# Startup and tail rework of the hand-synchronised tower kernel: output grouping, PE warm-up, first-tile split, half-width first and last contractions, last fold and last output row

A Trainium2 kernel in raw Bass, reviewed for correctness before it was run.

## The reference

~~~python
import numpy as np
import jax
import jax.numpy as jnp
def _softmax(x, axis=-1):
    return jax.nn.softmax(x, axis=axis)
def _gelu(x):
    return jax.nn.gelu(x, approximate=True)
def _silu(x):
    return jax.nn.silu(x)
def _sigmoid(x):
    return jax.nn.sigmoid(x)
def _layernorm(x, axis=-1, eps=1e-05):
    m = jnp.mean(x, axis=axis, keepdims=True)
    v = jnp.var(x, axis=axis, keepdims=True)
    return (x - m) / jnp.sqrt(v + eps)
def _scatter_add(tgt, idx, src, axis=0):
    return tgt.at[idx].add(src)
def _segment_sum(src, seg, n):
    return jax.ops.segment_sum(src, seg, n)
kernel_name = 'mk_dlrm_tower_d1_rec_r8_18cb6b'
def setup_inputs(seed: int=0):
    np.random.seed(seed)
    _w = jnp.asarray
    def _rec_inputs():
        import jax
        import jax.numpy as jnp
        _tk = jax.random.key(seed)
        dense_ctx = jax.random.normal(jax.random.fold_in(_tk, 190), (2048, 16), jnp.float32)
        ids = jnp.stack([jax.random.randint(jax.random.fold_in(_tk, 200 + f), (2048,), 0, v, jnp.int32) for f, v in enumerate([125000, 12500, 1000, 1000, 12500, 1250, 125000, 12500, 1000, 1250, 1250, 1000, 1250, 1250, 1250, 125000, 1000, 125000, 1250, 12500, 12500, 1000, 1000, 12500, 125000, 12500, 1250, 1250, 1000, 125000, 1000, 12500])], axis=1)
        tbl_0 = 0.05 * jax.random.normal(jax.random.fold_in(_tk, 500 + 0), (125000, 16), jnp.float32)
        tbl_1 = 0.05 * jax.random.normal(jax.random.fold_in(_tk, 500 + 1), (12500, 16), jnp.float32)
        tbl_2 = 0.05 * jax.random.normal(jax.random.fold_in(_tk, 500 + 2), (1000, 16), jnp.float32)
        tbl_3 = 0.05 * jax.random.normal(jax.random.fold_in(_tk, 500 + 3), (1000, 16), jnp.float32)
        tbl_4 = 0.05 * jax.random.normal(jax.random.fold_in(_tk, 500 + 4), (12500, 16), jnp.float32)
        tbl_5 = 0.05 * jax.random.normal(jax.random.fold_in(_tk, 500 + 5), (1250, 16), jnp.float32)
        tbl_6 = 0.05 * jax.random.normal(jax.random.fold_in(_tk, 500 + 6), (125000, 16), jnp.float32)
        tbl_7 = 0.05 * jax.random.normal(jax.random.fold_in(_tk, 500 + 7), (12500, 16), jnp.float32)
        tbl_8 = 0.05 * jax.random.normal(jax.random.fold_in(_tk, 500 + 8), (1000, 16), jnp.float32)
        tbl_9 = 0.05 * jax.random.normal(jax.random.fold_in(_tk, 500 + 9), (1250, 16), jnp.float32)
        tbl_10 = 0.05 * jax.random.normal(jax.random.fold_in(_tk, 500 + 10), (1250, 16), jnp.float32)
        tbl_11 = 0.05 * jax.random.normal(jax.random.fold_in(_tk, 500 + 11), (1000, 16), jnp.float32)
        tbl_12 = 0.05 * jax.random.normal(jax.random.fold_in(_tk, 500 + 12), (1250, 16), jnp.float32)
        tbl_13 = 0.05 * jax.random.normal(jax.random.fold_in(_tk, 500 + 13), (1250, 16), jnp.float32)
        tbl_14 = 0.05 * jax.random.normal(jax.random.fold_in(_tk, 500 + 14), (1250, 16), jnp.float32)
        tbl_15 = 0.05 * jax.random.normal(jax.random.fold_in(_tk, 500 + 15), (125000, 16), jnp.float32)
        tbl_16 = 0.05 * jax.random.normal(jax.random.fold_in(_tk, 500 + 16), (1000, 16), jnp.float32)
        tbl_17 = 0.05 * jax.random.normal(jax.random.fold_in(_tk, 500 + 17), (125000, 16), jnp.float32)
        tbl_18 = 0.05 * jax.random.normal(jax.random.fold_in(_tk, 500 + 18), (1250, 16), jnp.float32)
        tbl_19 = 0.05 * jax.random.normal(jax.random.fold_in(_tk, 500 + 19), (12500, 16), jnp.float32)
        tbl_20 = 0.05 * jax.random.normal(jax.random.fold_in(_tk, 500 + 20), (12500, 16), jnp.float32)
        tbl_21 = 0.05 * jax.random.normal(jax.random.fold_in(_tk, 500 + 21), (1000, 16), jnp.float32)
        tbl_22 = 0.05 * jax.random.normal(jax.random.fold_in(_tk, 500 + 22), (1000, 16), jnp.float32)
        tbl_23 = 0.05 * jax.random.normal(jax.random.fold_in(_tk, 500 + 23), (12500, 16), jnp.float32)
        tbl_24 = 0.05 * jax.random.normal(jax.random.fold_in(_tk, 500 + 24), (125000, 16), jnp.float32)
        tbl_25 = 0.05 * jax.random.normal(jax.random.fold_in(_tk, 500 + 25), (12500, 16), jnp.float32)
        tbl_26 = 0.05 * jax.random.normal(jax.random.fold_in(_tk, 500 + 26), (1250, 16), jnp.float32)
        tbl_27 = 0.05 * jax.random.normal(jax.random.fold_in(_tk, 500 + 27), (1250, 16), jnp.float32)
        tbl_28 = 0.05 * jax.random.normal(jax.random.fold_in(_tk, 500 + 28), (1000, 16), jnp.float32)
        tbl_29 = 0.05 * jax.random.normal(jax.random.fold_in(_tk, 500 + 29), (125000, 16), jnp.float32)
        tbl_30 = 0.05 * jax.random.normal(jax.random.fold_in(_tk, 500 + 30), (1000, 16), jnp.float32)
        tbl_31 = 0.05 * jax.random.normal(jax.random.fold_in(_tk, 500 + 31), (12500, 16), jnp.float32)
        _rk = jax.random.fold_in(_tk, 7)
        W_top1 = 0.0693375 * jax.random.normal(jax.random.fold_in(_tk, 801), (208, 512), jnp.float32)
        W_top2 = 0.0441942 * jax.random.normal(jax.random.fold_in(_tk, 802), (512, 256), jnp.float32)
        W_top3 = 0.0625 * jax.random.normal(jax.random.fold_in(_tk, 803), (256, 1), jnp.float32)
        b_top1 = jnp.zeros((512,), jnp.float32)
        b_top2 = jnp.zeros((256,), jnp.float32)
        return (dense_ctx, ids, tbl_0, tbl_1, tbl_2, tbl_3, tbl_4, tbl_5, tbl_6, tbl_7, tbl_8, tbl_9, tbl_10, tbl_11, tbl_12, tbl_13, tbl_14, tbl_15, tbl_16, tbl_17, tbl_18, tbl_19, tbl_20, tbl_21, tbl_22, tbl_23, tbl_24, tbl_25, tbl_26, tbl_27, tbl_28, tbl_29, tbl_30, tbl_31, W_top1, b_top1, W_top2, b_top2, W_top3)
    dense_ctx, ids, tbl_0, tbl_1, tbl_2, tbl_3, tbl_4, tbl_5, tbl_6, tbl_7, tbl_8, tbl_9, tbl_10, tbl_11, tbl_12, tbl_13, tbl_14, tbl_15, tbl_16, tbl_17, tbl_18, tbl_19, tbl_20, tbl_21, tbl_22, tbl_23, tbl_24, tbl_25, tbl_26, tbl_27, tbl_28, tbl_29, tbl_30, tbl_31, W_top1, b_top1, W_top2, b_top2, W_top3 = _rec_inputs()
    def _L0_rec_setup():
        import jax, jax.numpy as jnp
        import numpy as np
        B, M, D = (2048, 32, 16)
        LAYERS = [64, 64, 64]
        key = jax.random.key(seed)
        ks = jax.random.split(key, 4)
        inp = {'embeddings': jax.random.normal(ks[0], (B, M, D), dtype=jnp.float32)}
        hk_1 = M
        for i, hk in enumerate(LAYERS):
            scale = (2.0 / (M * hk_1 + hk)) ** 0.5
            inp[f'W{i}'] = jax.random.normal(ks[i + 1], (M, hk_1, hk), dtype=jnp.float32) * scale
            hk_1 = hk
        return inp
    _L0_rec_all = _L0_rec_setup()
    _L0_rec_in = {k: v for k, v in _L0_rec_all.items() if k in ('W0', 'W1', 'W2')}
    del _L0_rec_all
    return {'dense_ctx': dense_ctx, 'ids': ids, 'tbl_0': tbl_0, 'tbl_1': tbl_1, 'tbl_2': tbl_2, 'tbl_3': tbl_3, 'tbl_4': tbl_4, 'tbl_5': tbl_5, 'tbl_6': tbl_6, 'tbl_7': tbl_7, 'tbl_8': tbl_8, 'tbl_9': tbl_9, 'tbl_10': tbl_10, 'tbl_11': tbl_11, 'tbl_12': tbl_12, 'tbl_13': tbl_13, 'tbl_14': tbl_14, 'tbl_15': tbl_15, 'tbl_16': tbl_16, 'tbl_17': tbl_17, 'tbl_18': tbl_18, 'tbl_19': tbl_19, 'tbl_20': tbl_20, 'tbl_21': tbl_21, 'tbl_22': tbl_22, 'tbl_23': tbl_23, 'tbl_24': tbl_24, 'tbl_25': tbl_25, 'tbl_26': tbl_26, 'tbl_27': tbl_27, 'tbl_28': tbl_28, 'tbl_29': tbl_29, 'tbl_30': tbl_30, 'tbl_31': tbl_31, 'W_top1': W_top1, 'b_top1': b_top1, 'W_top2': W_top2, 'b_top2': b_top2, 'W_top3': W_top3, 'L0_rec_W0': _L0_rec_in['W0'], 'L0_rec_W1': _L0_rec_in['W1'], 'L0_rec_W2': _L0_rec_in['W2']}
def reference(dense_ctx, ids, tbl_0, tbl_1, tbl_2, tbl_3, tbl_4, tbl_5, tbl_6, tbl_7, tbl_8, tbl_9, tbl_10, tbl_11, tbl_12, tbl_13, tbl_14, tbl_15, tbl_16, tbl_17, tbl_18, tbl_19, tbl_20, tbl_21, tbl_22, tbl_23, tbl_24, tbl_25, tbl_26, tbl_27, tbl_28, tbl_29, tbl_30, tbl_31, W_top1, b_top1, W_top2, b_top2, W_top3, L0_rec_W0, L0_rec_W1, L0_rec_W2):
    import jax
    import jax.numpy as jnp
    def _L0_rec_ref(embeddings, W0, W1, W2):
        import jax, jax.numpy as jnp
        import numpy as np
        B, M, D = (2048, 32, 16)
        LAYERS = [64, 64, 64]
        x0 = embeddings
        xk = x0
        outs = []
        for W in (W0, W1, W2):
            xk = jax.nn.relu(jnp.einsum('bmd,bhd,mhk->bkd', x0, xk, W))
            outs.append(jnp.sum(xk, axis=2))
        return jnp.concatenate(outs, axis=1)
    e = jnp.stack([tbl_0[ids[:, 0]], tbl_1[ids[:, 1]], tbl_2[ids[:, 2]], tbl_3[ids[:, 3]], tbl_4[ids[:, 4]], tbl_5[ids[:, 5]], tbl_6[ids[:, 6]], tbl_7[ids[:, 7]], tbl_8[ids[:, 8]], tbl_9[ids[:, 9]], tbl_10[ids[:, 10]], tbl_11[ids[:, 11]], tbl_12[ids[:, 12]], tbl_13[ids[:, 13]], tbl_14[ids[:, 14]], tbl_15[ids[:, 15]], tbl_16[ids[:, 16]], tbl_17[ids[:, 17]], tbl_18[ids[:, 18]], tbl_19[ids[:, 19]], tbl_20[ids[:, 20]], tbl_21[ids[:, 21]], tbl_22[ids[:, 22]], tbl_23[ids[:, 23]], tbl_24[ids[:, 24]], tbl_25[ids[:, 25]], tbl_26[ids[:, 26]], tbl_27[ids[:, 27]], tbl_28[ids[:, 28]], tbl_29[ids[:, 29]], tbl_30[ids[:, 30]], tbl_31[ids[:, 31]]], axis=1)
    z = _L0_rec_ref(e, L0_rec_W0, L0_rec_W1, L0_rec_W2)
    z = z.reshape(z.shape[0], -1)
    h = jnp.concatenate([z, dense_ctx], axis=1)
    h = jnp.maximum(h @ W_top1 + b_top1, 0.0)
    h = jnp.maximum(h @ W_top2 + b_top2, 0.0)
    y = h @ W_top3
    return y
_drawn_inputs = setup_inputs
def setup_inputs(seed=0):
    import zlib
    import numpy as np
    out = dict(_drawn_inputs(seed))
    spreads = {'b_top1': (0.0, 2.0), 'b_top2': (0.0, 0.8)}
    factors = {'tbl_0': 8.0,
     'tbl_1': 8.0,
     'tbl_2': 8.0,
     'tbl_3': 8.0,
     'tbl_4': 8.0,
     'tbl_5': 8.0,
     'tbl_6': 8.0,
     'tbl_7': 8.0,
     'tbl_8': 8.0,
     'tbl_9': 8.0,
     'tbl_10': 8.0,
     'tbl_11': 8.0,
     'tbl_12': 8.0,
     'tbl_13': 8.0,
     'tbl_14': 8.0,
     'tbl_15': 8.0,
     'tbl_16': 8.0,
     'tbl_17': 8.0,
     'tbl_18': 8.0,
     'tbl_19': 8.0,
     'tbl_20': 8.0,
     'tbl_21': 8.0,
     'tbl_22': 8.0,
     'tbl_23': 8.0,
     'tbl_24': 8.0,
     'tbl_25': 8.0,
     'tbl_26': 8.0,
     'tbl_27': 8.0,
     'tbl_28': 8.0,
     'tbl_29': 8.0,
     'tbl_30': 8.0,
     'tbl_31': 8.0,
     'L0_rec_W0': 3.395,
     'L0_rec_W1': 8.0,
     'L0_rec_W2': 8.0,
     'dense_ctx': 7.29}
    for name, (base, spread) in spreads.items():
        noise = np.random.default_rng([zlib.crc32(name.encode()), seed]).standard_normal(out[name].shape)
        drawn = base * np.exp(spread * noise) if base else spread * noise
        out[name] = jnp.asarray(drawn.astype(out[name].dtype))
    for name, factor in factors.items():
        out[name] = (out[name] * factor).astype(out[name].dtype)
    return out
~~~

## The kernel before

This version passed the check below.

~~~python
from contextlib import ExitStack
import concourse.bass as bass
import numpy as np
from concourse import mybir
FP32 = mybir.dt.float32
F32R = mybir.dt.float32r
I32 = mybir.dt.int32
U32 = mybir.dt.uint32
ACT = mybir.ActivationFunctionType
ALU = mybir.AluOpType
AXIS = mybir.AxisListType
B, M, D, K = 2048, 32, 16, 64
NB = 128
BT = B // NB
BLK = 512
BLOCKS = B * D // BLK
PAIRS = BLOCKS // 2
H1, H2, ND = 512, 256, 16
ST = 5
GT = 4
UNITS = BLOCKS * GT
OFF = 6
LAST = UNITS + OFF
KEPT = 10
PARTS = [(1, 32, 96), (0, 0, 32), (0, 96, 128)]
BUFS = {1: 3, 2: 2}
TURN_AT = (0, 0)
SUMS_AT = {(1, 0): 0, (1, 3): 1, (2, 2): 2, (3, 1): 3, (4, 0): 4}
L0_AT = {(3, 0): 0, (3, 2): 1, (4, 1): 2, (4, 3): 3, (5, 1): 4}
PIECES = 9
GROUPS = [(0, 4), (4, 4), (8, 4), (12, 2), (14, 1), (15, 1)]
LAST_GROUP = len(GROUPS) - 1
def pieces_at():
    at = {}
    for g, (first, tiles) in enumerate(GROUPS[:-1]):
        start = 16 * (first + tiles - 1) + 31
        for q in range(PIECES):
            if g < 3:
                at[start + 8 * (q // 2) + 2 * (q % 2), 2] = (g, q)
            elif g == 3:
                at[start + 2 + 2 * q, 2] = (g, q)
            else:
                at[start + 3 + q // 3, 1 + q % 3] = (g, q)
    return at
PIECES_AT = pieces_at()
def next_pair(n):
    return (n // 8 + 1, n % 8) if n // 8 + 1 < PAIRS else (None, None)
def tower(nc, dense_t, ids, tables, w_top1, b_top1, w_top2, b_top2, w_top3, w0_pairs, w0_all, w1, w2,
          sel_sums, identity, x0_rows, out):
    with ExitStack() as ctx:
        def sb(name, shape, dt=FP32):
            return ctx.enter_context(nc.sbuf_tensor(name, shape, dt))
        def pb(name, shape):
            return ctx.enter_context(nc.psum_tensor(name, shape, FP32))
        def sem(name):
            return ctx.enter_context(nc.semaphore(name))
        ident_r = sb("ident_r", [128, 128], F32R)
        sums = sb("sums", [128, ST, 128], F32R)
        u = sb("u", [128, ST, K])
        wk = {1: sb("w1s", [128, 16, K]), 2: sb("w2s", [128, 16, K])}
        wt_a = sb("wt_a", [128, H1])
        wt_b = sb("wt_b", [K + ND + 1, H1])
        wt2 = sb("wt2", [128, H1 // 128, H2])
        wt3 = sb("wt3", [128, H2 // 128])
        bt2 = sb("bt2", [128, H2 // 128])
        idx = sb("idx", [128, BT, M], I32)
        emb = [sb(f"emb{i}", [128, M, D]) for i in range(2)]
        parts = sb("parts", [128, D, 2, M], F32R)
        x0 = [sb(f"x0_{i}", [128, BLK], F32R) for i in range(2)]
        sq = [sb(f"sq{i}", [128, 2, BLK]) for i in range(2)]
        prod = {l: sb(f"prod{l}", [128, BUFS[l], GT, BLK]) for l in (1, 2)}
        kept = sb("kept", [128, KEPT, GT, BLK])
        zin = sb("zin", [128, 6, BLK])
        x3f = sb("x3f", [128, 4, BLK])
        x3 = x3f[0:K, :, :]
        fields = x3f[96:128, 0:2, :]
        z12 = sb("z12", [128, 2, 4 * NB])
        z3d = sb("z3d", [K + ND + 1, 2, 4 * NB])
        h1 = sb("h1", [128, H1 // 128, 4 * NB])
        h2 = sb("h2", [128, H2 // 128, 4 * NB])
        y = sb("y", [128, BT])
        flat = prod[1][:, :, :, :].rearrange("p a b n -> p (a b n)")
        pairs_in = flat[:, 0:2 * ST * K].rearrange("p (a t k) -> p a t k", a=2, t=ST)
        at = 2 * ST * K
        all_in = flat[0:M, at:at + 2 * M * K].rearrange("p (m k) -> p m k", k=K)
        at += 2 * M * K
        wsum = flat[0:M, at:at + K]
        at += K
        ident = flat[:, at:at + 128]
        flat = prod[2][:, :, :, :].rearrange("p a b n -> p (a b n)")
        sums_raw = flat[:, 0:ST * 128].rearrange("p (t c) -> p t c", c=128)
        twice = flat[:, ST * 128:ST * 128 + ST * K].rearrange("p (t k) -> p t k", k=K)
        xp = {1: pb("xp1", [128, BLK]), 2: pb("xp2", [128, BLK])}
        accs = pb("accs", [128, 2, BLK])
        acc0 = pb("acc0", [128, BLK])
        wide = pb("wide", [128, 2, BLK])
        exch = pb("exch", [128, BLK])
        s_ids0 = sem("ids_first_loaded")
        s_ids = sem("ids_loaded")
        s_const = sem("consts_loaded")
        s_w0 = sem("w0_loaded")
        s_w12 = sem("w12_loaded")
        s_wtop = sem("wtop_loaded")
        s_gather = [sem(f"gathered{i}") for i in range(2)]
        s_sel = sem("selectors_ready")
        s_dense = [sem(f"dense_loaded{i}") for i in range(2)]
        s_wadd = sem("w0_added")
        s_u = sem("u_ready")
        s_high = sem("high_ready")
        s_low = sem("low_ready")
        s_wide = sem("wide_ready")
        s_took = sem("wide_taken")
        s_l0 = sem("l0_tile_done")
        s_stored = sem("fields_stored")
        s_kept = [sem(f"rows_kept{i}") for i in range(KEPT)]
        s_prod = {1: sem("prod1_ready"), 2: sem("prod2_ready")}
        s_done = {1: sem("unit1_done"), 2: sem("unit2_done")}
        s_x = {1: sem("x1_ready"), 2: sem("x2_ready")}
        s_xz = {1: sem("x1_taken"), 2: sem("x2_taken"), 3: sem("x3_taken")}
        s_zp = sem("z12_pair_added")
        s_zt = sem("z12_folding")
        s_z12 = sem("z12_ready")
        s_z3p = sem("z3_pair_added")
        s_z3t = sem("z3_folding")
        s_z3 = sem("z3_ready")
        s_ev = sem("event_ready")
        s_taken = sem("event_taken")
        s_out = sem("out_stored")
        block = ctx.enter_context(nc.Block())
        @block.sync
        def _(sp):
            sp.dma_start(idx[:, 0, :], ids[0:NB, :]).then_inc(s_ids0, 16)
            sp.dma_start(ident, identity).then_inc(s_const, 16)
            sp.dma_start(sums_raw, sel_sums).then_inc(s_const, 16)
            sp.dma_start(idx[:, 1:BT, :], ids[NB:B, :].rearrange("(t p) f -> p t f", p=NB)).then_inc(s_ids, 16)
            for l, w in ((1, w1), (2, w2)):
                for lo, r in ((0, 0), (32, 1), (64, 1), (96, 0)):
                    sp.dma_start(wk[l][lo:lo + 32, :, :],
                                 w.rearrange("(r t) h k -> r h t k", r=2)[r, lo % 64:lo % 64 + 32])\
                        .then_inc(s_w12, 16)
            sp.dma_start(wt_a[:, :], w_top1[0:2 * K, :]).then_inc(s_wtop, 16)
            sp.dma_start(wt_b[0:K + ND, :], w_top1[2 * K:3 * K + ND, :]).then_inc(s_wtop, 16)
            sp.dma_start(wt_b[K + ND:K + ND + 1, :], b_top1.rearrange("(a n) -> a n", a=1)).then_inc(s_wtop, 16)
            sp.dma_start(wt2[:, :, :], w_top2.rearrange("(k p) n -> p k n", p=128)).then_inc(s_wtop, 16)
            sp.dma_start(wt3[:, :], w_top3.rearrange("(k p) n -> p (k n)", p=128),
                         allow_slow_non_contiguous=True).then_inc(s_wtop, 16)
            sp.dma_start(bt2[:, :], b_top2.rearrange("(k p) -> p k", p=128),
                         allow_slow_non_contiguous=True).then_inc(s_wtop, 16)
            def store_fields(p):
                sp.wait_ge(s_took, 6 * p + 2)
                sp.dma_start(x0_rows[p].rearrange("j m n -> m j n"), fields).then_inc(s_stored, 16)
            def keep_rows(n):
                s, g = n // 4, n % 4
                if n >= KEPT:
                    sp.wait_ge(s_prod[2], n - KEPT + 1)
                for r, lo, hi in PARTS:
                    row = 16 * r + GT * g
                    sp.dma_start(
                        kept[lo:hi, n % KEPT, :, :].rearrange("p a n -> p (a n)"),
                        x0_rows[s // 2, s % 2:s % 2 + 1, row:row + GT, :].rearrange("j m n -> j (m n)")
                        .to_broadcast([hi - lo, GT * BLK])).then_inc(s_kept[n % KEPT], 16)
            def store_y(g):
                first, tiles = GROUPS[g]
                sp.wait_ge(s_taken, 7 * g + (7 if g < LAST_GROUP else 4))
                sp.dma_start(out.rearrange("(t p) one -> p (t one)", p=NB)[:, first:first + tiles],
                             y[:, first:first + tiles], allow_slow_non_contiguous=True).then_inc(s_out, 16)
            store_fields(0)
            for n in range(UNITS):
                if n == 8 or (n % 8 == 6 and 6 < n and n // 8 + 1 < PAIRS):
                    store_fields((n + 2) // 8)
                if n % 8 == 0:
                    sp.wait_ge(s_stored, 16 * (n // 8 + 1))
                keep_rows(n)
            for g in range(len(GROUPS)):
                store_y(g)
            sp.wait_ge(s_out, 16 * len(GROUPS))
        @block.gpsimd
        def _(pool):
            def gather(t, lo, hi):
                if lo == 0 and t >= 2:
                    pool.wait_ge(s_high, t - 1)
                    pool.wait_ge(s_low, t - 1)
                for m in range(lo, hi):
                    pool.indirect_dma_start(
                        emb[t % 2][:, m, :], None, tables[m],
                        bass.IndirectOffsetOnAxis(ap=idx[:, t, m:m + 1].bitcast(U32), axis=0)
                    ).then_inc(s_gather[t % 2], 16)
            def z12_pair(pair):
                a = 2 * (pair % 3)
                pool.wait_ge(s_xz[1], 2 * pair + 2)
                pool.wait_ge(s_xz[2], 2 * pair + 2)
                pool.tensor_tensor(zin[:, a, :], zin[:, a, :], zin[:, a + 1, :], ALU.add).then_inc(s_zp, 1)
            def z12_fold(t):
                a, b = 2 * (2 * t % 3), 2 * ((2 * t + 1) % 3)
                pool.wait_ge(s_zp, 2 * t + 2)
                pool.tensor_tensor(zin[:, a, :], zin[:, a, :], zin[:, b, :], ALU.add).then_inc(s_zt, 1)
                pool.wait_ge(s_zt, 2 * t + 1)
                pool.tensor_tensor(zin[:, a, 0:2 * NB], zin[:, a, 0:2 * NB], zin[:, a, 2 * NB:4 * NB],
                                   ALU.add).then_inc(s_zt, 1)
                pool.wait_ge(s_zt, 2 * t + 2)
                g = [i for i, (first, tiles) in enumerate(GROUPS) if first <= t < first + tiles][0]
                c = (t - GROUPS[g][0]) * NB
                if g >= 2:
                    pool.wait_ge(s_ev, 7 * (g - 2) + 4)
                pool.tensor_tensor(z12[:, g % 2, c:c + NB], zin[:, a, 0:NB], zin[:, a, NB:2 * NB],
                                   ALU.add).then_inc(s_z12, 1)
            def z3_pair(pair):
                a = 2 * (pair % 2)
                pool.wait_ge(s_xz[3], 2 * pair + 2)
                pool.tensor_tensor(x3[:, a, :], x3[:, a, :], x3[:, a + 1, :], ALU.add).then_inc(s_z3p, 1)
            def z3_fold(t):
                pool.wait_ge(s_z3p, 2 * t + 2)
                pool.tensor_tensor(x3[:, 0, :], x3[:, 0, :], x3[:, 2, :], ALU.add).then_inc(s_z3t, 1)
                pool.wait_ge(s_z3t, 2 * t + 1)
                pool.tensor_tensor(x3[:, 0, 0:2 * NB], x3[:, 0, 0:2 * NB], x3[:, 0, 2 * NB:4 * NB],
                                   ALU.add).then_inc(s_z3t, 1)
                pool.wait_ge(s_z3t, 2 * t + 2)
                g = [i for i, (first, tiles) in enumerate(GROUPS) if first <= t < first + tiles][0]
                c = (t - GROUPS[g][0]) * NB
                if g >= 2:
                    pool.wait_ge(s_ev, 7 * (g - 2) + 4)
                pool.tensor_tensor(z3d[0:K, g % 2, c:c + NB], x3[:, 0, 0:NB], x3[:, 0, NB:2 * NB],
                                   ALU.add).then_inc(s_z3, 1)
            pool.wait_ge(s_ids0, 16)
            gather(0, 0, M)
            pool.wait_ge(s_ids, 16)
            gather(1, 0, M)
            for s in range(BLOCKS + 1):
                t, quarter = (s + 2) // 4, (s + 2) % 4
                if t + 2 < BT:
                    if s == 0:
                        gather(2, 0, M // 2)
                    gather(t + 2, quarter * M // 4, (quarter + 1) * M // 4)
                if s < BLOCKS and s % 2:
                    z12_pair(s // 2)
                if s < BLOCKS and s % 4 == 3:
                    z12_fold(s // 4)
                if s > 0 and (s - 1) % 2:
                    z3_pair((s - 1) // 2)
                if s > 0 and (s - 1) % 4 == 3:
                    z3_fold((s - 1) // 4)
        @block.scalar
        def _(act):
            act.dma_start(pairs_in, w0_pairs).then_inc(s_w0, 16)
            act.dma_start(all_in, w0_all).then_inc(s_w0, 16)
            def load_dense(g):
                first, tiles = GROUPS[g]
                if g >= 2:
                    act.wait_ge(s_ev, 7 * (g - 2) + 4)
                act.dma_start(z3d[K:K + ND + 1, g % 2, 0:tiles * NB],
                              dense_t[:, first * NB:(first + tiles) * NB]).then_inc(s_dense[g % 2], 16)
            def split_high(t):
                act.wait_ge(s_gather[t % 2], 16 * M * (t // 2 + 1))
                nc.scalar.copy(parts[:, :, 0, :], emb[t % 2][:, :, :].rearrange("p m d -> p d m"))\
                    .then_inc(s_high, 1)
            def take_x0(p):
                act.wait_ge(s_wide, 6 * p + 1)
                nc.scalar.copy(x0[p % 2][:, :], wide[:, 0, :]).then_inc(s_took, 1)
            def square(p, t):
                k = ST * p + t
                if k >= 2:
                    act.wait_ge(s_l0, k - 1)
                act.wait_ge(s_wide, 6 * p + 2 + t)
                if t == 0:
                    if p:
                        act.wait_ge(s_stored, 16 * p)
                    nc.scalar.copy(fields, wide[0:M, :, :])
                nc.scalar.activation(sq[k % 2][:, :, :], wide[:, :, :], ACT.Square).then_inc(s_took, 1)
            def take_x1(s):
                j = s % 2
                act.wait_ge(s_l0, ST * (s // 2 + 1))
                if s:
                    act.wait_ge(s_prod[1], 4 * s)
                src = acc0[64 * j:64 * j + 64, :]
                nc.scalar.activation(xp[1][0:64, :], src, ACT.Relu)
                nc.scalar.activation(xp[1][64:128, :], src, ACT.Relu).then_inc(s_x[1], 1)
                if s >= 6:
                    act.wait_ge(s_z12, (s - 6) // 4 + 1)
                nc.scalar.activation(zin[0:64, s % 6, :], src, ACT.Relu).then_inc(s_xz[1], 1)
            def take_x2(s):
                act.wait_ge(s_done[1], 4 * s + 4)
                if s:
                    act.wait_ge(s_prod[2], 4 * s)
                src = accs[0:64, s % 2, :]
                nc.scalar.activation(xp[2][0:64, :], src, ACT.Relu)
                nc.scalar.activation(xp[2][64:128, :], src, ACT.Relu).then_inc(s_x[2], 1)
                if s >= 6:
                    act.wait_ge(s_z12, (s - 6) // 4 + 1)
                nc.scalar.activation(zin[64:128, s % 6, :], src, ACT.Relu).then_inc(s_xz[2], 1)
            def take_x3(s):
                act.wait_ge(s_done[2], 4 * s + 4)
                if s >= 4:
                    act.wait_ge(s_z3, s // 4)
                nc.scalar.activation(x3[:, s % 4, :], accs[64:128, s % 2, :], ACT.Relu).then_inc(s_xz[3], 1)
            def take_event(g, e):
                first, tiles = GROUPS[g]
                n = tiles * NB
                act.wait_ge(s_ev, 7 * g + e + 1)
                if e < 4:
                    nc.scalar.activation(h1[:, e, 0:n], exch[:, 0:n], ACT.Relu).then_inc(s_taken, 1)
                elif e < 6:
                    nc.scalar.activation(h2[:, e - 4, 0:n], exch[:, 0:n], ACT.Relu,
                                         bias=bt2[:, e - 4:e - 3]).then_inc(s_taken, 1)
                else:
                    nc.scalar.copy(y[:, first:first + tiles], exch[:, 0:tiles]).then_inc(s_taken, 1)
                if e == 3 and g + 2 < len(GROUPS):
                    load_dense(g + 2)
            def take_last(e):
                act.wait_ge(s_ev, 7 * LAST_GROUP + e + 1)
                if e == 0:
                    nc.scalar.activation(h1[:, :, 0:NB], exch[:, :].rearrange("p (c n) -> p c n", n=NB),
                                         ACT.Relu).then_inc(s_taken, 1)
                elif e < 3:
                    nc.scalar.activation(h2[:, e - 1, 0:NB], wide[:, e - 1, 0:NB], ACT.Relu,
                                         bias=bt2[:, e - 1:e]).then_inc(s_taken, 1)
                else:
                    nc.scalar.copy(y[:, BT - 1:BT], exch[:, 0:1]).then_inc(s_taken, 1)
            load_dense(0)
            load_dense(1)
            split_high(0)
            take_x0(0)
            for t in range(ST):
                square(0, t)
            take_x1(0)
            act.wait_ge(s_wtop, 16 * 6)
            for n in range(LAST):
                p, o = next_pair(n)
                for i in range(GT):
                    if n % 16 == 4 and i == 1 and n // 16 + 1 < BT:
                        split_high(n // 16 + 1)
                    if n % 4 == (OFF - 1) % 4 and i == 0 and 0 <= n - OFF + 1 < UNITS:
                        take_x2((n - OFF + 1) // 4)
                    if n % 4 == (OFF + 4) % 4 and i == 0 and n >= OFF + 4:
                        take_x3((n - OFF - 4) // 4)
                    if p and (o, i) == TURN_AT:
                        take_x0(p)
                    if p and (o, i) in SUMS_AT:
                        square(p, SUMS_AT[o, i])
                    if n % 4 == 2 and i == 0 and n + 2 < UNITS:
                        take_x1((n + 2) // 4)
                    if (n, i) in PIECES_AT:
                        g, q = PIECES_AT[n, i]
                        if q < 4 or q == 8:
                            take_event(g, min(q, 6))
                        elif q % 2:
                            take_event(g, 4 + (q - 4) // 2)
            take_x3(BLOCKS - 1)
            for e in range(4):
                take_last(e)
        @block.vector
        def _(dve):
            dve.wait_ge(s_const, 16 * 2)
            nc.vector.tensor_copy(sums[:, :, :], sums_raw).then_inc(s_sel, 1)
            nc.vector.tensor_copy(ident_r[:, :], ident).then_inc(s_sel, 1)
            dve.wait_ge(s_w0, 16 * 2)
            nc.vector.tensor_tensor(twice, pairs_in[:, 0, :, :], pairs_in[:, 1, :, :], ALU.add)\
                .then_inc(s_wadd, 1)
            nc.vector.tensor_reduce(wsum, all_in.rearrange("p m k -> p k m"), AXIS.X, ALU.add).then_inc(s_wadd, 1)
            dve.wait_ge(s_wadd, 2)
            nc.vector.tensor_scalar(u[:, :, :], twice, 0.5, None, ALU.mult).then_inc(s_wadd, 1)
            dve.wait_ge(s_wadd, 3)
            nc.vector.scalar_tensor_tensor(u[0:M, 0, :], wsum, -0.5, twice[0:M, 0, :], ALU.mult, ALU.add)\
                .then_inc(s_u, 1)
            def split_low(t):
                dve.wait_ge(s_high, t + 1)
                nc.vector.tensor_tensor(parts[:, :, 1, :], emb[t % 2][:, :, :].rearrange("p m d -> p d m"),
                                        parts[:, :, 0, :].bitcast(FP32), ALU.subtract).then_inc(s_low, 1)
            def products(layer, q):
                if q % 4 == 0:
                    dve.wait_ge(s_x[layer], q // 4 + 1)
                if layer == 1:
                    dve.wait_ge(s_kept[q % KEPT], 48 * (q // KEPT + 1))
                if q >= BUFS[layer]:
                    dve.wait_ge(s_done[layer], q - BUFS[layer] + 1)
                nc.vector.tensor_tensor(prod[layer][:, q % BUFS[layer], :, :], kept[:, q % KEPT, :, :],
                                        xp[layer][:, :].unsqueeze(1).to_broadcast([128, GT, BLK]),
                                        ALU.mult).then_inc(s_prod[layer], 1)
            split_low(0)
            for n in range(LAST):
                if n < UNITS:
                    products(1, n)
                if n >= OFF:
                    products(2, n - OFF)
                if n % 16 == 6 and n // 16 + 1 < BT:
                    split_low(n // 16 + 1)
        @block.tensor
        def _(pe):
            mm = nc.tensor.matmul
            def turn(p):
                if p % 2 == 0:
                    pe.wait_ge(s_low, p // 2 + 1)
                if p:
                    pe.wait_ge(s_took, 6 * p)
                for i in range(4):
                    d = 8 * (p % 2) + 2 * i
                    last = mm(wide[:, 0, i * NB:(i + 1) * NB],
                              parts[:, d:d + 2, :, :].rearrange("p j a m -> p (j a m)"), ident_r[:, :],
                              start=True, stop=True)
                last.then_inc(s_wide, 1)
            def sum_fields(p, t):
                pe.wait_ge(s_took, 6 * p + 1 + t)
                for j in range(2):
                    last = mm(wide[:, j, :], sums[64 * j:64 * j + 64, t, :], x0[p % 2][64 * j:64 * j + 64, :],
                              start=True, stop=True)
                last.then_inc(s_wide, 1)
            def l0_tile(p, t):
                k = ST * p + t
                pe.wait_ge(s_took, 6 * p + 2 + t)
                if t == 0 and p:
                    pe.wait_ge(s_xz[1], 2 * p)
                for j in range(2):
                    last = mm(acc0[64 * j:64 * j + 64, :], u[:, t, :], sq[k % 2][:, j, :],
                              start=t == 0, stop=t == ST - 1)
                last.then_inc(s_l0, 1)
            def contract(layer, q, i):
                t = GT * (q % 4) + i
                s = q // 4
                if i == 0:
                    pe.wait_ge(s_prod[layer], q + 1)
                if t == 0 and s >= 2:
                    pe.wait_ge(s_xz[layer + 1], s - 1)
                last = mm(accs[64 * (layer - 1):64 * layer, s % 2, :], wk[layer][:, t, :],
                          prod[layer][:, q % BUFS[layer], i, :], start=t == 0, stop=t == 15)
                if i == GT - 1:
                    last.then_inc(s_done[layer], 1)
            def h1_rows(g, q, at):
                n = GROUPS[g][1] * NB
                for src, w in ((z12[:, g % 2, 0:n], wt_a), (z3d[:, g % 2, 0:n], wt_b)):
                    for c in range(2):
                        col = 128 * q + 64 * c
                        last = mm(exch[64 * c:64 * c + 64, at:at + n], w[:, col:col + 64], src,
                                  start=w is wt_a, stop=w is wt_b)
                return last
            def h2_rows(g, j, bank, steps):
                n = GROUPS[g][1] * NB
                for k in steps:
                    for c in range(2):
                        col = 128 * j + 64 * c
                        last = mm(bank[64 * c:64 * c + 64, 0:n], wt2[:, k, col:col + 64], h1[:, k, 0:n],
                                  start=k == 0, stop=k == 3)
                return last
            def y_rows(g):
                for t in range(GROUPS[g][1]):
                    for k in range(2):
                        for c in range(2):
                            b = t * NB + 64 * c
                            last = mm(exch[64 * c:64 * c + 64, t:t + 1], h2[:, k, b:b + 64],
                                      wt3[:, k:k + 1], start=k == 0, stop=k == 1)
                return last
            def sums_ready(g):
                first, tiles = GROUPS[g]
                pe.wait_ge(s_dense[g % 2], 16 * (g // 2 + 1))
                pe.wait_ge(s_z12, first + tiles)
                pe.wait_ge(s_z3, first + tiles)
            def piece(g, q):
                if q < 4 or q % 2 == 0:
                    e = 7 * g + (q if q < 4 else q // 2 + 2)
                    if e:
                        pe.wait_ge(s_taken, e)
                if q == 0:
                    sums_ready(g)
                if q < 4:
                    h1_rows(g, q, 0).then_inc(s_ev, 1)
                elif q < 8:
                    last = h2_rows(g, (q - 4) // 2, exch, (0, 1) if q % 2 == 0 else (2, 3))
                    if q % 2:
                        last.then_inc(s_ev, 1)
                else:
                    y_rows(g).then_inc(s_ev, 1)
            pe.wait_ge(s_sel, 2)
            turn(0)
            pe.wait_ge(s_u, 1)
            for t in range(ST):
                sum_fields(0, t)
                if t:
                    l0_tile(0, t - 1)
            l0_tile(0, ST - 1)
            pe.wait_ge(s_w12, 16 * 8)
            pe.wait_ge(s_wtop, 16 * 6)
            for n in range(LAST):
                p, o = next_pair(n)
                for i in range(GT):
                    if n < UNITS:
                        contract(1, n, i)
                    if n >= OFF:
                        contract(2, n - OFF, i)
                    if p and (o, i) == TURN_AT:
                        turn(p)
                    if p and (o, i) in SUMS_AT:
                        sum_fields(p, SUMS_AT[o, i])
                    if p and (o, i) in L0_AT:
                        l0_tile(p, L0_AT[o, i])
                    if (n, i) in PIECES_AT:
                        piece(*PIECES_AT[n, i])
            g = LAST_GROUP
            pe.wait_ge(s_taken, 7 * g)
            sums_ready(g)
            for q in range(4):
                last = h1_rows(g, q, q * NB)
            last.then_inc(s_ev, 1)
            pe.wait_ge(s_taken, 7 * g + 1)
            for j in range(2):
                h2_rows(g, j, wide[:, j, :], range(4)).then_inc(s_ev, 1)
            pe.wait_ge(s_taken, 7 * g + 3)
            y_rows(g).then_inc(s_ev, 1)
def kernel(**inputs):
    import numpy as _np
    import concourse.bacc as _bacc
    from concourse import mybir as _mybir
    from concourse.bass_utils import run_bass_kernel_spmd as _run
    nc = _bacc.Bacc("TRN2", target_bir_lowering=False, num_devices=1)
    arrays = {}
    def dram(name, a):
        a = _np.ascontiguousarray(a)
        arrays[f"in_{name}"] = a
        return nc.dram_tensor(f"in_{name}", a.shape, _mybir.dt.from_np(a.dtype), kind="ExternalInput").ap()
    args = {n: dram(n, inputs[n]) for n in inputs if n not in ("dense_ctx", "L0_rec_W0")}
    p = _np.arange(128)[:, None, None]
    t = _np.arange(ST)[None, :, None]
    q = _np.arange(128)[None, None, :]
    shift = 4 * t + q // M
    sel_sums = (((p % M == q % M) | (p % M == (q % M + shift) % M)) & (shift <= M // 2)).astype(_np.float32)
    w0 = _np.asarray(inputs["L0_rec_W0"])
    w0_pairs = _np.zeros((128, 2, ST, K), _np.float32)
    for s in range(M // 2 + 1):
        for a in range(M):
            row, tile = s % 4 * M + a, s // 4
            w0_pairs[row, 0, tile] = w0[a, (a + s) % M]
            if s < M // 2:
                w0_pairs[row, 1, tile] = w0[(a + s) % M, a]
    w0_all = _np.concatenate([w0, w0.transpose(1, 0, 2)], axis=1)
    dense_t = _np.concatenate([_np.asarray(inputs["dense_ctx"]).T, _np.ones((1, B), _np.float32)])
    x0_rows = nc.dram_tensor("x0_rows", (PAIRS, 2, M, BLK), FP32, kind="Internal").ap()
    out = nc.dram_tensor("out_0", (B, 1), FP32, kind="ExternalOutput").ap()
    tower(nc, dram("dense_t", dense_t), args["ids"], [args[f"tbl_{f}"] for f in range(M)],
          args["W_top1"], args["b_top1"], args["W_top2"], args["b_top2"], args["W_top3"],
          dram("w0_pairs", w0_pairs), dram("w0_all", w0_all), args["L0_rec_W1"], args["L0_rec_W2"],
          dram("sel_sums", sel_sums),
          dram("identity", _np.eye(128, dtype=_np.float32)), x0_rows, out)
    r = _run(nc, [arrays], core_ids=[0])
    return r.results[0]["out_0"]
~~~

## The change

The steady loop stays as it is; the change shortens the time before it and after it. At the start, filler matmuls keep the tensor engine active, the first embedding tile is split in two halves so the first transposes begin earlier, and the vector engine shares the first field copy. The first layer-1 block and the last layer-2 block are contracted into both partition halves of a bank, so each relu handles half as many columns. At the end, tiles 12 to 14 form one group that runs inside the loop, the last layer-3 fold is divided between Pool and the vector engine, and the last 128 outputs come out as one contiguous row.

~~~diff
--- before.py
+++ after.py
@@ -27,23 +27,24 @@
 TURN_AT = (0, 0)
 SUMS_AT = {(1, 0): 0, (1, 3): 1, (2, 2): 2, (3, 1): 3, (4, 0): 4}
 L0_AT = {(3, 0): 0, (3, 2): 1, (4, 1): 2, (4, 3): 3, (5, 1): 4}
 PIECES = 9
-GROUPS = [(0, 4), (4, 4), (8, 4), (12, 2), (14, 1), (15, 1)]
+GROUPS = [(0, 4), (4, 4), (8, 4), (12, 3), (15, 1)]
 LAST_GROUP = len(GROUPS) - 1
 def pieces_at():
     at = {}
     for g, (first, tiles) in enumerate(GROUPS[:-1]):
         start = 16 * (first + tiles - 1) + 31
         for q in range(PIECES):
             if g < 3:
                 at[start + 8 * (q // 2) + 2 * (q % 2), 2] = (g, q)
-            elif g == 3:
-                at[start + 2 + 2 * q, 2] = (g, q)
             else:
-                at[start + 3 + q // 3, 1 + q % 3] = (g, q)
+                at[start - 7 + q, 2] = (g, q)
     return at
 PIECES_AT = pieces_at()
+HALF = BLK // 2
+def halved(layer, s):
+    return (layer, s) in ((1, 0), (2, BLOCKS - 1))
 def next_pair(n):
     return (n // 8 + 1, n % 8) if n // 8 + 1 < PAIRS else (None, None)
 def tower(nc, dense_t, ids, tables, w_top1, b_top1, w_top2, b_top2, w_top3, w0_pairs, w0_all, w1, w2,
           sel_sums, identity, x0_rows, out):
@@ -78,8 +79,10 @@
         z3d = sb("z3d", [K + ND + 1, 2, 4 * NB])
         h1 = sb("h1", [128, H1 // 128, 4 * NB])
         h2 = sb("h2", [128, H2 // 128, 4 * NB])
         y = sb("y", [128, BT])
+        y_last = sb("y_last", [1, NB])
+        mark = sb("mark", [1, 1])
         flat = prod[1][:, :, :, :].rearrange("p a b n -> p (a b n)")
         pairs_in = flat[:, 0:2 * ST * K].rearrange("p (a t k) -> p a t k", a=2, t=ST)
         at = 2 * ST * K
         all_in = flat[0:M, at:at + 2 * M * K].rearrange("p (m k) -> p m k", k=K)
@@ -109,8 +112,13 @@
         s_high = sem("high_ready")
         s_low = sem("low_ready")
         s_wide = sem("wide_ready")
         s_took = sem("wide_taken")
+        s_warm = sem("first_gathers_issued")
+        s_high0 = sem("first_high_ready")
+        s_low0 = sem("first_low_ready")
+        s_first0 = sem("first_block_fields_copied")
+        s_fields0 = sem("second_block_fields_copied")
         s_l0 = sem("l0_tile_done")
         s_stored = sem("fields_stored")
         s_kept = [sem(f"rows_kept{i}") for i in range(KEPT)]
         s_prod = {1: sem("prod1_ready"), 2: sem("prod2_ready")}
@@ -122,8 +130,9 @@
         s_z12 = sem("z12_ready")
         s_z3p = sem("z3_pair_added")
         s_z3t = sem("z3_folding")
         s_z3 = sem("z3_ready")
+        s_z3l = sem("z3_last_folding")
         s_ev = sem("event_ready")
         s_taken = sem("event_taken")
         s_out = sem("out_stored")
         block = ctx.enter_context(nc.Block())
@@ -146,9 +155,13 @@
                          allow_slow_non_contiguous=True).then_inc(s_wtop, 16)
             sp.dma_start(bt2[:, :], b_top2.rearrange("(k p) -> p k", p=128),
                          allow_slow_non_contiguous=True).then_inc(s_wtop, 16)
             def store_fields(p):
-                sp.wait_ge(s_took, 6 * p + 2)
+                if p == 0:
+                    sp.wait_ge(s_fields0, 1)
+                    sp.wait_ge(s_first0, 1)
+                else:
+                    sp.wait_ge(s_took, 6 * p + 2)
                 sp.dma_start(x0_rows[p].rearrange("j m n -> m j n"), fields).then_inc(s_stored, 16)
             def keep_rows(n):
                 s, g = n // 4, n % 4
                 if n >= KEPT:
@@ -160,11 +173,15 @@
                         x0_rows[s // 2, s % 2:s % 2 + 1, row:row + GT, :].rearrange("j m n -> j (m n)")
                         .to_broadcast([hi - lo, GT * BLK])).then_inc(s_kept[n % KEPT], 16)
             def store_y(g):
                 first, tiles = GROUPS[g]
-                sp.wait_ge(s_taken, 7 * g + (7 if g < LAST_GROUP else 4))
-                sp.dma_start(out.rearrange("(t p) one -> p (t one)", p=NB)[:, first:first + tiles],
-                             y[:, first:first + tiles], allow_slow_non_contiguous=True).then_inc(s_out, 16)
+                if g < LAST_GROUP:
+                    sp.wait_ge(s_taken, 7 * g + 7)
+                    sp.dma_start(out.rearrange("(t p) one -> p (t one)", p=NB)[:, first:first + tiles],
+                                 y[:, first:first + tiles], allow_slow_non_contiguous=True).then_inc(s_out, 16)
+                else:
+                    sp.wait_ge(s_taken, 7 * g + 4)
+                    sp.dma_start(out.rearrange("b one -> one b")[:, first * NB:B], y_last[:, :]).then_inc(s_out, 16)
             store_fields(0)
             for n in range(UNITS):
                 if n == 8 or (n % 8 == 6 and 6 < n and n // 8 + 1 < PAIRS):
                     store_fields((n + 2) // 8)
@@ -207,8 +224,17 @@
             def z3_pair(pair):
                 a = 2 * (pair % 2)
                 pool.wait_ge(s_xz[3], 2 * pair + 2)
                 pool.tensor_tensor(x3[:, a, :], x3[:, a, :], x3[:, a + 1, :], ALU.add).then_inc(s_z3p, 1)
+            def z3_last_but_one():
+                pool.wait_ge(s_z3p, PAIRS - 1)
+                pool.wait_ge(s_xz[3], BLOCKS - 1)
+                pool.tensor_tensor(x3[:, 0, :], x3[:, 0, :], x3[:, 2, :], ALU.add).then_inc(s_z3t, 1)
+                pool.wait_ge(s_z3t, 2 * BT - 1)
+                pool.tensor_tensor(x3[:, 0, 0:2 * NB], x3[:, 0, 0:2 * NB], x3[:, 0, 2 * NB:4 * NB],
+                                   ALU.add).then_inc(s_z3t, 1)
+                pool.wait_ge(s_z3t, 2 * BT)
+                pool.tensor_tensor(x3[:, 0, 0:NB], x3[:, 0, 0:NB], x3[:, 0, NB:2 * NB], ALU.add).then_inc(s_z3t, 1)
             def z3_fold(t):
                 pool.wait_ge(s_z3p, 2 * t + 2)
                 pool.tensor_tensor(x3[:, 0, :], x3[:, 0, :], x3[:, 2, :], ALU.add).then_inc(s_z3t, 1)
                 pool.wait_ge(s_z3t, 2 * t + 1)
@@ -221,9 +247,11 @@
                     pool.wait_ge(s_ev, 7 * (g - 2) + 4)
                 pool.tensor_tensor(z3d[0:K, g % 2, c:c + NB], x3[:, 0, 0:NB], x3[:, 0, NB:2 * NB],
                                    ALU.add).then_inc(s_z3, 1)
             pool.wait_ge(s_ids0, 16)
-            gather(0, 0, M)
+            gather(0, 0, 22)
+            pool.memset(mark[:, :], 0.0).then_inc(s_warm, 1)
+            gather(0, 22, M)
             pool.wait_ge(s_ids, 16)
             gather(1, 0, M)
             for s in range(BLOCKS + 1):
                 t, quarter = (s + 2) // 4, (s + 2) % 4
@@ -234,12 +262,13 @@
                 if s < BLOCKS and s % 2:
                     z12_pair(s // 2)
                 if s < BLOCKS and s % 4 == 3:
                     z12_fold(s // 4)
-                if s > 0 and (s - 1) % 2:
+                if s > 0 and (s - 1) % 2 and s < BLOCKS:
                     z3_pair((s - 1) // 2)
-                if s > 0 and (s - 1) % 4 == 3:
+                if s > 0 and (s - 1) % 4 == 3 and s < BLOCKS:
                     z3_fold((s - 1) // 4)
+            z3_last_but_one()
         @block.scalar
         def _(act):
             act.dma_start(pairs_in, w0_pairs).then_inc(s_w0, 16)
             act.dma_start(all_in, w0_all).then_inc(s_w0, 16)
@@ -248,8 +277,13 @@
                 if g >= 2:
                     act.wait_ge(s_ev, 7 * (g - 2) + 4)
                 act.dma_start(z3d[K:K + ND + 1, g % 2, 0:tiles * NB],
                               dense_t[:, first * NB:(first + tiles) * NB]).then_inc(s_dense[g % 2], 16)
+            def split_first_high():
+                act.wait_ge(s_gather[0], 16 * M)
+                for half, signal in ((slice(0, D // 2), s_high0), (slice(D // 2, D), s_high)):
+                    nc.scalar.copy(parts[:, half, 0, :], emb[0][:, :, half].rearrange("p m d -> p d m"))\
+                        .then_inc(signal, 1)
             def split_high(t):
                 act.wait_ge(s_gather[t % 2], 16 * M * (t // 2 + 1))
                 nc.scalar.copy(parts[:, :, 0, :], emb[t % 2][:, :, :].rearrange("p m d -> p d m"))\
                     .then_inc(s_high, 1)
@@ -260,11 +294,13 @@
                 k = ST * p + t
                 if k >= 2:
                     act.wait_ge(s_l0, k - 1)
                 act.wait_ge(s_wide, 6 * p + 2 + t)
-                if t == 0:
-                    if p:
-                        act.wait_ge(s_stored, 16 * p)
+                if t == 0 and p == 0:
+                    nc.scalar.copy(fields[:, 0, :], wide[0:M, 0, :]).then_inc(s_first0, 1)
+                    act.wait_ge(s_fields0, 1)
+                elif t == 0:
+                    act.wait_ge(s_stored, 16 * p)
                     nc.scalar.copy(fields, wide[0:M, :, :])
                 nc.scalar.activation(sq[k % 2][:, :, :], wide[:, :, :], ACT.Square).then_inc(s_took, 1)
             def take_x1(s):
                 j = s % 2
@@ -280,19 +316,33 @@
             def take_x2(s):
                 act.wait_ge(s_done[1], 4 * s + 4)
                 if s:
                     act.wait_ge(s_prod[2], 4 * s)
-                src = accs[0:64, s % 2, :]
-                nc.scalar.activation(xp[2][0:64, :], src, ACT.Relu)
-                nc.scalar.activation(xp[2][64:128, :], src, ACT.Relu).then_inc(s_x[2], 1)
+                if halved(1, s):
+                    src = [(accs[64 * c:64 * c + 64, s % 2, 0:HALF], slice(HALF * c, HALF * c + HALF))
+                           for c in range(2)]
+                else:
+                    src = [(accs[0:64, s % 2, :], slice(0, BLK))]
+                for half in range(2):
+                    for bank, cols in src:
+                        last = nc.scalar.activation(xp[2][64 * half:64 * half + 64, cols], bank, ACT.Relu)
+                last.then_inc(s_x[2], 1)
                 if s >= 6:
                     act.wait_ge(s_z12, (s - 6) // 4 + 1)
-                nc.scalar.activation(zin[64:128, s % 6, :], src, ACT.Relu).then_inc(s_xz[2], 1)
+                for bank, cols in src:
+                    last = nc.scalar.activation(zin[64:128, s % 6, cols], bank, ACT.Relu)
+                last.then_inc(s_xz[2], 1)
             def take_x3(s):
                 act.wait_ge(s_done[2], 4 * s + 4)
                 if s >= 4:
                     act.wait_ge(s_z3, s // 4)
-                nc.scalar.activation(x3[:, s % 4, :], accs[64:128, s % 2, :], ACT.Relu).then_inc(s_xz[3], 1)
+                if halved(2, s):
+                    for c in range(2):
+                        last = nc.scalar.activation(x3[:, s % 4, HALF * c:HALF * c + HALF],
+                                                    accs[64 * c:64 * c + 64, s % 2, 0:HALF], ACT.Relu)
+                else:
+                    last = nc.scalar.activation(x3[:, s % 4, :], accs[64:128, s % 2, :], ACT.Relu)
+                last.then_inc(s_xz[3], 1)
             def take_event(g, e):
                 first, tiles = GROUPS[g]
                 n = tiles * NB
                 act.wait_ge(s_ev, 7 * g + e + 1)
@@ -313,12 +363,12 @@
                 elif e < 3:
                     nc.scalar.activation(h2[:, e - 1, 0:NB], wide[:, e - 1, 0:NB], ACT.Relu,
                                          bias=bt2[:, e - 1:e]).then_inc(s_taken, 1)
                 else:
-                    nc.scalar.copy(y[:, BT - 1:BT], exch[:, 0:1]).then_inc(s_taken, 1)
+                    nc.scalar.copy(y_last[:, :], exch[0:1, 0:NB]).then_inc(s_taken, 1)
             load_dense(0)
             load_dense(1)
-            split_high(0)
+            split_first_high()
             take_x0(0)
             for t in range(ST):
                 square(0, t)
             take_x1(0)
@@ -360,8 +410,27 @@
             nc.vector.tensor_scalar(u[:, :, :], twice, 0.5, None, ALU.mult).then_inc(s_wadd, 1)
             dve.wait_ge(s_wadd, 3)
             nc.vector.scalar_tensor_tensor(u[0:M, 0, :], wsum, -0.5, twice[0:M, 0, :], ALU.mult, ALU.add)\
                 .then_inc(s_u, 1)
+            def split_first_low():
+                for half, ready, signal in ((slice(0, D // 2), s_high0, s_low0), (slice(D // 2, D), s_high, s_low)):
+                    dve.wait_ge(ready, 1)
+                    nc.vector.tensor_tensor(parts[:, half, 1, :], emb[0][:, :, half].rearrange("p m d -> p d m"),
+                                            parts[:, half, 0, :].bitcast(FP32), ALU.subtract).then_inc(signal, 1)
+            def z3_last():
+                dve.wait_ge(s_xz[3], BLOCKS)
+                nc.vector.tensor_tensor(x3[:, 3, 0:2 * NB], x3[:, 3, 0:2 * NB], x3[:, 3, 2 * NB:4 * NB],
+                                        ALU.add).then_inc(s_z3l, 1)
+                dve.wait_ge(s_z3l, 1)
+                nc.vector.tensor_tensor(x3[:, 3, 0:NB], x3[:, 3, 0:NB], x3[:, 3, NB:2 * NB],
+                                        ALU.add).then_inc(s_z3l, 1)
+                dve.wait_ge(s_z3l, 2)
+                dve.wait_ge(s_z3t, 2 * BT + 1)
+                g = LAST_GROUP
+                dve.wait_ge(s_ev, 7 * (g - 2) + 4)
+                dve.wait_ge(s_z3, BT - 1)
+                nc.vector.tensor_tensor(z3d[0:K, g % 2, 0:NB], x3[:, 3, 0:NB], x3[:, 0, 0:NB],
+                                        ALU.add).then_inc(s_z3, 1)
             def split_low(t):
                 dve.wait_ge(s_high, t + 1)
                 nc.vector.tensor_tensor(parts[:, :, 1, :], emb[t % 2][:, :, :].rearrange("p m d -> p d m"),
                                         parts[:, :, 0, :].bitcast(FP32), ALU.subtract).then_inc(s_low, 1)
@@ -374,23 +443,27 @@
                     dve.wait_ge(s_done[layer], q - BUFS[layer] + 1)
                 nc.vector.tensor_tensor(prod[layer][:, q % BUFS[layer], :, :], kept[:, q % KEPT, :, :],
                                         xp[layer][:, :].unsqueeze(1).to_broadcast([128, GT, BLK]),
                                         ALU.mult).then_inc(s_prod[layer], 1)
-            split_low(0)
+            split_first_low()
+            dve.wait_ge(s_wide, 2)
+            nc.vector.tensor_copy(fields[:, 1, :], wide[0:M, 1, :]).then_inc(s_fields0, 1)
             for n in range(LAST):
                 if n < UNITS:
                     products(1, n)
                 if n >= OFF:
                     products(2, n - OFF)
                 if n % 16 == 6 and n // 16 + 1 < BT:
                     split_low(n // 16 + 1)
+            z3_last()
         @block.tensor
         def _(pe):
             mm = nc.tensor.matmul
             def turn(p):
-                if p % 2 == 0:
+                if p == 0:
+                    pe.wait_ge(s_low0, 1)
+                else:
                     pe.wait_ge(s_low, p // 2 + 1)
-                if p:
                     pe.wait_ge(s_took, 6 * p)
                 for i in range(4):
                     d = 8 * (p % 2) + 2 * i
                     last = mm(wide[:, 0, i * NB:(i + 1) * NB],
@@ -418,10 +491,18 @@
                 if i == 0:
                     pe.wait_ge(s_prod[layer], q + 1)
                 if t == 0 and s >= 2:
                     pe.wait_ge(s_xz[layer + 1], s - 1)
-                last = mm(accs[64 * (layer - 1):64 * layer, s % 2, :], wk[layer][:, t, :],
-                          prod[layer][:, q % BUFS[layer], i, :], start=t == 0, stop=t == 15)
+                if t == 0 and (layer, s) in ((2, 0), (2, BLOCKS - 1)):
+                    pe.wait_ge(s_xz[2], s + 1)
+                if halved(layer, s):
+                    for c in range(2):
+                        last = mm(accs[64 * c:64 * c + 64, s % 2, 0:HALF], wk[layer][:, t, :],
+                                  prod[layer][:, q % BUFS[layer], i, HALF * c:HALF * c + HALF],
+                                  start=t == 0, stop=t == 15)
+                else:
+                    last = mm(accs[64 * (layer - 1):64 * layer, s % 2, :], wk[layer][:, t, :],
+                              prod[layer][:, q % BUFS[layer], i, :], start=t == 0, stop=t == 15)
                 if i == GT - 1:
                     last.then_inc(s_done[layer], 1)
             def h1_rows(g, q, at):
                 n = GROUPS[g][1] * NB
@@ -466,8 +547,14 @@
                     if q % 2:
                         last.then_inc(s_ev, 1)
                 else:
                     y_rows(g).then_inc(s_ev, 1)
+            def keep_busy(count):
+                for _ in range(count):
+                    mm(exch[0:64, :], wt_a[:, 0:64], wt_a[:, :], start=True, stop=True)
+            pe.wait_ge(s_wtop, 16 * 6)
+            pe.wait_ge(s_warm, 1)
+            keep_busy(8)
             pe.wait_ge(s_sel, 2)
             turn(0)
             pe.wait_ge(s_u, 1)
             for t in range(ST):
@@ -475,9 +562,9 @@
                 if t:
                     l0_tile(0, t - 1)
             l0_tile(0, ST - 1)
             pe.wait_ge(s_w12, 16 * 8)
-            pe.wait_ge(s_wtop, 16 * 6)
+            keep_busy(4)
             for n in range(LAST):
                 p, o = next_pair(n)
                 for i in range(GT):
                     if n < UNITS:
@@ -501,9 +588,11 @@
             pe.wait_ge(s_taken, 7 * g + 1)
             for j in range(2):
                 h2_rows(g, j, wide[:, j, :], range(4)).then_inc(s_ev, 1)
             pe.wait_ge(s_taken, 7 * g + 3)
-            y_rows(g).then_inc(s_ev, 1)
+            for k in range(2):
+                last = mm(exch[0:1, 0:NB], wt3[:, k:k + 1], h2[:, k, 0:NB], start=k == 0, stop=k == 1)
+            last.then_inc(s_ev, 1)
 def kernel(**inputs):
     import numpy as _np
     import concourse.bacc as _bacc
     from concourse import mybir as _mybir
~~~

## The check

The check is the build for the chip, then a run in the instruction-level simulator with its race detector on. The run must end, and the outputs must be finite and agree with the reference within bounds. The ways it can end:

A. it passes
B. a data race: two accesses to the same memory (SBUF, PSUM or DRAM) that nothing orders, a PSUM bank conflict among them
C. a semaphore race: a wait that different increments can meet, or an increment or clear that is not ordered with a wait and can change what the wait sees
D. deadlock or hang: instructions wait on each other for ever, whether the build finds the cycle, the simulator stops, or the run times out
E. NaN or inf turns up in an output or on the way
F. wrong values: finite, but they differ from the reference by more than the check allows
G. a read of memory that was never written or still holds another tile's data, or an access out of bounds
H. the build refuses the kernel: no space, an operand or instruction that the hardware rules do not allow, or a check of the builder such as low-precision accumulation
I. the chip stops the program with an error

## The review, before the run

**Half-width contractions, the riskiest part.** `halved` is true for (1, 0) and (2, 63).
- Block (1, 0) now also writes `accs[64:128, 0, 0:256]`, which belongs to layer 2. `contract(2, 0, 0)` first waits `s_xz[2] >= 1`, the last read in `take_x2(0)`. Block (1, 2) already had that wait.
- Block (2, 63) takes `accs[0:64, 1]` from layer 1. It waits `s_xz[2] >= 64` and `s_xz[3] >= 62`, so both old readers of bank 1 have finished.
- `take_x3(62)` reads bank 0 meanwhile. The two halves lie in different quadrants, so neither `start` clears the other's written bits (the Trainium skill, "PSUM — Partial Sum Buffer").
- No cycle: PE at n=6 needs ACT at n=5, which needs PE n=3. PE at n=258 needs ACT n=257, which needs PE n=255 and DVE n=257.

**Groups.** Five groups put group 3 in slot 1 and group 4 in slot 0.
- Group 3's pieces run at n=248..256, after group 2's last at 239. At 248 PE waits `s_z3 >= 15`. That needs `take_x3(59)` at ACT n=246, which needs PE n=245.
- ACT also runs `take_x1(62)` at 246. It needs DVE n=247, which needs PE n=244, and `s_z12 >= 15`, which needs only blocks up to 59.
- Each later piece waits for an ACT event one or two steps back; 249 to 256 close the same way.
- Dense loads: slot 0 gets three (48), slot 1 two (32), matching `16 * (g // 2 + 1)`.
- `s_taken` and `s_ev` reach 28 before the last group and 32 after it; `s_out` ends at 80.

**Last layer-3 fold, the place deserving least trust.** Pool now makes 31 pairs and 15 folds, so `s_z3t` is 30 on entry to `z3_last_but_one`.
- It then waits 31 and 32, and DVE waits 33.
- Slot 0 holds blocks 60+61 and gains 62; DVE folds 63 in slot 3 and adds the two. All four blocks count once.
- `s_z3` has two incrementing engines, but DVE waits `s_z3` at `BT - 1` before its own increment, so the 16th is always DVE's.
- The write to `z3d[0:K, 0]` waits `s_ev >= 18`, group 2's last h1 read. DVE's dependent steps wait on `s_z3l`.

**First tile.**
- `turn(0)` reads d 0..7 after `s_low0`; `turn(1)` reads d 8..15 after `s_low >= 1`. `s_high` and `s_low` still count one per tile.
- `gather(2)` waits on the second half's signals, which follow the first half's reads in engine order.

**First fields.**
- ACT copies `wide[0:M, 0]` while DVE copies `wide[0:M, 1]`: two different banks.
- ACT waits `s_fields0` before Square, so PE's `s_took >= 2` also covers the DVE read.
- `store_fields(0)` waits both signals. The next overwrite of `fields` waits `s_stored`.

**Filler matmuls.** They read `wt_a` after `s_wtop >= 96` and write `exch`, which ACT first reads after a later `s_ev`. `s_warm` comes from Pool after 22 gathers that wait only for ids. There is no cycle and no NaN operand.

**Last output row.** Stationary `wt3[:, k:k+1]` and moving `h2[:, k, 0:NB]` give [1, 128], the required orientation. `exch` is free after `s_taken >= 31`. The DRAM slice 1920..2047 is contiguous and disjoint from the other stores.

**Space.** Declared SBUF totals about 207.7 KB per partition, against about 212,800 bytes usable (the Trainium skill, "SBUF — State Buffer"). PSUM keeps its eight banks.

**Numerics.** Only fp32 addition order changes.

What remains is an operand form new to this kernel: the one-column stationary and the DVE copy from partition 0 to partition 96. Both look legal.

A 87%, B 4%, C 2%, D 2%, E 0.5%, F 1.5%, G 1%, H 2%, I 0%.

Forecast: A.

## The result

The version passed the check. It also gave the right result on a Trainium2 chip.

## Which parts matter

Each of these was run through the same check:

- the change without its part at lines 364 to 392 (from `def split_low(t):`) of the kernel before: deadlocked ("DeadlockException: Deadlock detected! / simulate(): machine quiescent with 42 timeline(s) still parked — deadlock: /   core 0 I-1488: parked on SemWait { wait: SyncWait { sync_type: semaphore, id: 140, ant_name: Some("x1_taken"), wait_mode: sem_ge_imm, wait_value: Some(2), wait_reg: None }, receive_overhead_ns: 8 }")
- the change without its part at lines 422 to 505 (from `last = mm(accs[64 * (layer - 1):64 * layer, s % 2, :], wk[layer][:, t,`) of the kernel before: read memory that it had not written, or went out of bounds ("RuntimeError: Attempt to read data for psum tensor accs (id: 3) accessed memory that's uninitialized")

## Why

The version passed the check and gave the right result on the chip. Two runs, each with a part left out, show two pairings the pass rests on. The rest is from reading the code.

**Field copy shared by ACT and DVE.** In code order, ACT's `square(0, 0)` copies block 0's fields, executes `act.wait_ge(s_fields0, 1)`, and only later comes `take_x1(0)`. The only increment of `s_fields0` is DVE's `nc.vector.tensor_copy(fields[:, 1, :], wide[0:M, 1, :]).then_inc(s_fields0, 1)`.

The run without the DVE part and the `turn` edit lacks that increment and deadlocked. Its message shows a wait on `x1_taken` for 2. Two places wait for that value: Pool's `z12_pair(0)` and PE's `l0_tile(1, 0)`. PE is held earlier, in `sum_fields(0, 1)`, which needs `s_took >= 2` from `square(0, 0)`. So the parked wait is Pool's. It waits for `take_x1(0)` and `take_x1(1)`, which ACT never reaches. This is a wait with no increment left, not a cycle.

The wait also orders PSUM: ACT's Square reads `wide[:, 1]` only after DVE has read it, and PE overwrites `wide` only after Square raises `s_took` to 2. Dropping the wait would let ACT and DVE read one bank and quadrant together; not run.

**Half-width blocks.** `take_x2(0)` reads `accs[64:128, 0, 0:HALF]`. At that point the only possible writer is the halved `contract(1, q, i)` for q 0 to 3. Layer 2's first contraction needs `s_prod[2] >= 1`, which needs the `s_x[2]` that `take_x2(0)` itself raises. The run without the PE part kept the halved reader and lost the halved writer. It stopped on uninitialized memory in `accs`, as this reading gives.

The added `pe.wait_ge(s_xz[2], s + 1)` matters because `s_x[2]` is raised before the `zin` activations read the same PSUM. Without it, `contract(2, 0, 0)` could write `accs[64:128, 0]`, and `contract(2, 252, 0)` could write `accs[0:64, 1]`, during those reads. No run isolates this wait: the second run removed it too, but stopped earlier, on the read of unwritten `accs`.

**Last layer-3 fold.** Pool makes 31 pairs and 15 folds, so `s_z3t` enters `z3_last_but_one` at 30 and ends at 33. DVE waits for `2 * BT + 1`, which is 33. Slot 0 holds blocks 60 and 61 and gains block 62; DVE folds block 63 in slot 3 and adds slot 0. `dve.wait_ge(s_z3, BT - 1)` stands before DVE's own increment, so the sixteenth count means tile 15 is folded. The wait states an order that already holds: `take_x3(60)` to `take_x3(63)` wait for `s_z3 >= 15` (`s // 4`), so `s_xz[3]` cannot reach 64, which DVE waits for first, until the 15 Pool folds are counted. No run leaves the wait out alone.

**Groups and tail.** Group 3 runs its nine pieces at n = 248 to 256. Its `s_z3 >= 15` needs `take_x3(59)`, at ACT trip 246. `s_taken` is 28 before the last group and 32 after; five stores give `s_out` 80.

**Fillers.** `keep_busy` reads `wt_a` after `s_wtop` reaches 96 and writes `exch` before any ACT read of it. Moving that wait below `keep_busy` would leave the weight read unordered; not run.

**Not settled.** Both removals stopped early, so neither reached the last fold, the new group or the last output row. Nothing shown says whether the change is faster.

## On a chip

The check's race detector counts unordered PSUM bank conflicts as races, and the version passed it. The chip run gave the right result, so for that run the stated result settles the values. It leaves open whether the `keep_busy` matmuls achieve anything: the Trainium skill, "TensorE: Matmul & The Clock Gate", says sustained activity releases the array's clock throttle, and no timing is shown.

## The review in hindsight

The review was right, at 87% for A. The step that carried it was pairing new accesses with the waits that order them. For the first fields it wrote that "ACT waits `s_fields0` before Square, so PE's `s_took >= 2` also covers the DVE read", and the deadlock run shows that this link has a single source. For the half-width blocks it found the new write to `accs[64:128, 0, 0:256]` and the `s_xz[2]` wait in front of `contract(2, 0, 0)`; the uninitialized-read run shows that the halved reader needs that writer.

It ranked the last layer-3 fold as deserving least trust and closed it with the counts 30, 31, 32 and 33, and with DVE's `s_z3` wait ahead of its own increment. No removal reached that code, so this ranking is neither confirmed nor contradicted.

One small gap: for the half-width blocks it named the last read in `take_x2` as what the wait covers, but did not say why `s_prod[2]` is not already enough. The reason is that `s_x[2]` is raised before the `zin` reads.

## What to carry to other kernels

When a change moves part of a job to another engine or splits a PSUM output differently, check the reader and the writer as one unit. The runs here show that a wait kept without its increment deadlocks, and that a halved read kept without its halved write reads unwritten PSUM. In a deadlock report, follow the parked wait back through code order, since the wait named may be several steps from the missing increment.
